# A change to a kernel

A Trainium2 kernel in raw Bass. Each change is traced through the code before it is run; then its result is given, and at the end why.

## The inputs

From the reference program:

~~~python
kernel_name = 'mk_flamingo_gated_d2_seqx_r4_41f237'
~~~

The reference program's inputs, by name, type and shape:

~~~text
x: float32 [2, 1024, 256]
ctx_1024: float32 [2, 77, 256]
fside_BxSxS2_0: float32 [2, 1024, 77]
g_xattn: float32 [2]
g_ffn: float32 [2]
L0_xattn_w_q: float32 [256, 256]
L0_xattn_w_k: float32 [256, 256]
L0_xattn_w_v: float32 [256, 256]
L0_xattn_w_o: float32 [256, 256]
L0_ffn_w1: float32 [1024, 256]
L0_ffn_w2: float32 [256, 1024]
L1_xattn_Wq: float32 [256, 256]
L1_xattn_bq: float32 [256]
L1_xattn_Wk: float32 [256, 256]
L1_xattn_bk: float32 [256]
L1_xattn_Wv: float32 [256, 256]
L1_xattn_bv: float32 [256]
L1_xattn_Wo: float32 [256, 256]
L1_xattn_bo: float32 [256]
L1_xattn_distance_scaling: float32 []
L1_ffn_router_w: float32 [8, 256]
L1_ffn_router_b: float32 [8]
L1_ffn_w1: float32 [8, 256, 1024]
L1_ffn_b1: float32 [8, 1024]
L1_ffn_w2: float32 [8, 1024, 256]
L1_ffn_b2: float32 [8, 256]
L1_ffn_gamma: float32 [256]
L1_ffn_beta: float32 [256]
~~~

## The kernel

This version passes the check below. Parts that the changes do not touch are left out, as marked.

~~~python
import numpy as np
from contextlib import ExitStack
import concourse.bass as bass
from concourse import mybir
F32, F16 = mybir.dt.float32, mybir.dt.float16
ALU = mybir.AluOpType
ACT = mybir.ActivationFunctionType
AX = mybir.AxisListType
B, S, D, H, KEYS, HID = 2, 1024, 256, 16, 77, 1024
HD = D // H
N = B * S
NT = N // 128
UR = 256
NU = N // UR
UPB = NU // B
DK = D // 128
FK = HID // 128
HH = H // 2
TPH = 5
KR = -(-HH * KEYS // TPH)
KC = KR * TPH
# ... lines 22 to 24 left out
SLOTS = max(VHN)
SX = 16.0
SW = 16.0
SY = SX * SW
SK = 16.0
SSC = SY * SK / HD ** -0.5
SM = 1024.0
SV = 64.0
SONE = SV / SX
SHIFT = 8.0
MAGIC = 1.5 * 2.0 ** 23
EPS = 1e-5
def build(nc, io):
    es = ExitStack()
    with es:
        def sb(name, shape, dt=F32):
            return es.enter_context(nc.sbuf_tensor(name, shape, dt))
        def sem(name):
            return es.enter_context(nc.semaphore(name))
# ... lines 44 to 47 left out
        ones16 = sb("ones16", [1, 128], F16)
        hmask = sb("hmask", [128, HH], F16)
# ... lines 50 to 52 left out
        xs = sb("xs", [128, NT, D])
        ctxT = sb("ctxT", [128, DK, B * KEYS])
        wraw = {}
        wspace = sb("wspace", [128, 2, 4, DK, D])
        space = sb("space", [128, 4 * HID])
        for l in (0, 1):
            for w in "qkvo":
                wraw[l, w] = wspace[:, l, "kvqo".index(w), :, :]
        whl = {}
        for l in (0, 1):
            for w in "qo":
                whl[l, w] = [sb(f"w{w}{l}_{p}", [128, DK, D], F16) for p in ("hi", "lo")]
        tw_raw = sb("tw_raw", [128, 2, DK * HID])
        tw1_raw = tw_raw[:, 0, :].rearrange("p (c n) -> p c n", c=DK)
        tw2_raw = tw_raw[:, 1, :].rearrange("p (c n) -> p c n", c=FK)
        tw1 = sb("tw1", [128, DK, HID], F16)
        tw2 = sb("tw2", [128, FK, D], F16)
        ew1_raw = space[:, 0:2 * HID].rearrange("p (c n) -> p c n", c=DK)
        ew2_raw = space[:, 2 * HID:].rearrange("p (c n) -> p c n", c=FK)
# ... lines 72 to 78 stand in the diff
        rows = [sb(f"rows_{p}", [1, 2, D], F16) for p in ("hi", "lo")]
        NSC = 5
        row = space[0:1, NT * KEYS + N:NT * KEYS + N + NSC + 2 * D]
        bc = sb("bc", [128, NSC + 2 * D])
# ... lines 83 to 85 left out
        dcol = sb("dcol", [128, 1])
        epsc = sb("epsc", [128, 4]); mhalf = sb("mhalf", [128, 2])
        distN = space[:, 0:NT * KEYS].rearrange("p (t k) -> p t k", k=KEYS)
        distT = space[0:KEYS, NT * KEYS:NT * KEYS + N]
        bN = sb("bN", [128, NT, KEYS], F16)
        bT = [sb(f"bT_{p}", [KEYS, N], F16) for p in ("hi", "lo")]
        k32 = sb("k32", [128, DK, B * KEYS])
        ksp = [sb(f"ksp_{p}", [128, DK, B * KEYS], F16) for p in ("hi", "lo")]
        v32 = sb("v32", [KEYS, B, D])
        vsp = [sb(f"vsp_{p}", [KEYS, B, D + HD], F16) for p in ("hi", "lo")]
        kt = [[sb(f"kt_{p}", [128, DK, B, KC], F16) for p in ("hi", "lo")]] * 2
        vo = [sb("vo", [KR, B, 2, TPH, SLOTS, VW], F16)] * 2
        vlo = [sb("vlo", [KR, B, 2, TPH, SLOTS, HD], F16)] * 2
        wsum = sb("wsum", [128, 2]); ws = sb("ws", [128, 2]); wrs = sb("wrs", [128, 2]); ws127 = sb("ws127", [128, 2])
        xT = [sb(f"xT_{p}", [128, DK, N], F16) for p in ("hi", "lo")]
        q = [sb(f"q_{p}", [128, 2, DK, UR], F16) for p in ("hi", "lo")]
        mx = sb("mx", [128, 2, 2, H]); m32 = sb("m32", [128, 2, H])
        mhl = sb("mhl", [128, 2, 2, 2 * H], F16)
        mT = sb("mT", [2 * H, 2, UR], F16)
        p32 = sb("p32", [KR, 4, 2, UR])
        pp = [sb(f"pp_{p}", [128, 2 * 2 * TPH * UR], F16) for p in ("hi", "lo")]
# ... lines 107 to 109 left out
        oT = [sb(f"oT_{p}", [128, 2, DK, UR], F16) for p in ("hi", "lo")]
# ... lines 111 to 117 left out
        hqT = wspace[:, 1].rearrange("p a b c -> p (a b c)").bitcast(F16).rearrange("p (a j c r) -> p a j c r", a=2, j=2, c=FK)
        eh32 = h32[:, :, :].rearrange("p a (b c r) -> p (a b) c r", b=2, c=2)
        ehT = [t[:, 0:2 * FK * UR].rearrange("p (a c r) -> p a c r", a=2, c=FK) for t in pp]
        y32, xgb = [hq1[:, i, :].rearrange("p (a j d) -> p a j d", a=2, j=2) for i in (0, 1)]
        ps = [es.enter_context(nc.psum_tensor(f"ps{i}", [128, 512], F32)) for i in range(2)]
        psD2 = es.enter_context(nc.psum_tensor("psD", [128, 2, 512], F32))
# ... lines 124 to 126 left out
        psD = [psD2[:, i, :] for i in range(2)]
        def hps(n):
            return (psD2, psBE)[n % 2][:, :, :].rearrange("p b c -> p (b c)")
        def hTps(j):
            return (psT[0], psQ)[j][:, :].bitcast(F16)[:, 0:FK * 128].rearrange("p (c r) -> p c r", c=FK)
        def eps_(n):
            return (psD2[:, 0, :], psD2[:, 1, :], psBE[:, 0, :], psBE[:, 1, :])[n % 4]
        d_x = [sem(f"d_x{u}") for u in range(NU)]
        d_ctx = sem("d_ctx"); d_row = sem("d_row"); d_col = sem("d_col")
        d_w = {k: sem(f"d_w{k[1]}{k[0]}") for k in wraw}
        d_tw1 = sem("d_tw1"); d_tw2 = sem("d_tw2"); d_ew1 = sem("d_ew1"); d_ew2 = sem("d_ew2")
        d_dist = sem("d_dist")
        d_out = [sem(f"d_out{i}") for i in (0, 1)]
        s_const = sem("s_const")
        s_bcp = sem("s_bcp"); s_bc = sem("s_bc"); s_gate = sem("s_gate"); s_gsc = sem("s_gsc")
# ... lines 142 to 148 stand in the diff
        n_dve, n_act, n_pool = [0], [0], [0]
        s_var = sem("s_var"); s_rs = sem("s_rs")
        class Stage:
            def __init__(self, tag, names):
                self.s = {n: sem(f"{n}_{tag}") for n in names.split()}
            def __getitem__(self, n):
                return self.s[n]
        A = [Stage(f"a{l}", "pq pm pmT psc ppv poT pwo pxT qhi qlo mx ms mTc exp phi plo norm oTh oTl res xn q1 xTh xTl")
             for l in (0, 1)]
        F = Stage("f0", "pm1 phT pm2 pxT gelu amax q1 hq hTc hTd res xn xTh xTl")
        E = Stage("f1", "pm1 pm2 relu hhi hlo y var xgb out")
        L0 = Stage("l0", "xn pxT xTh xTl")
        C_ONES, C_ID, C_HMASK, C_SEL, C_VM, C_MIND, C_ID16, C_IDM, C_ALL = range(1, 10)
        def ge(eng, s, n):
            if n > 0:
                eng.wait_ge(s, n)
        def parts(tile, u):
            return [t[:, :, u * UR:(u + 1) * UR] for t in tile]
        block = es.enter_context(nc.Block())
# ... lines 168 to 173 stand in the diff
            for l in (0, 1):
# ... lines 175 to 187 stand in the diff
            sp.dma_start(ew2_raw[:, :, :], io["ew2"][0].rearrange("(c p) n -> p c n", p=128)).then_inc(d_ew2, 16)
            for u in range(NU):
                sp.wait_ge(E["out"], u + 1)
                sp.dma_start(io["out"][u * UR:(u + 1) * UR, :].rearrange("(t p) d -> p t d", p=128),
                             y32[:, u % 2, :, :]).then_inc(d_out[u % 2], 16)
            for i in (0, 1):
                sp.wait_ge(d_out[i], 16 * NU // 2)
        @block.gpsimd
        def _(pool):
            def link(i):
                n_pool[0] += 1
                i.then_inc(c_pool, 1)
                pool.wait_ge(c_pool, n_pool[0])
            def diag(t, v):
                link(nc.gpsimd.memset(t[:, :], 0.0))
                nc.gpsimd.affine_select(out=t[:, :], in_=t[:, :], compare_op=ALU.not_equal, fill=v, base=0,
                                        pattern=[[-1, 128]], channel_multiplier=1).then_inc(s_const, 1)
            def keys_low(l):
                pool.wait_ge(s_ks, l + 1)
                for c in range(DK):
                    for b in range(B):
                        i = nc.gpsimd.tensor_tensor(
                            kt[l][1][:, c, b, 0:HH * KEYS].rearrange("p (h k) -> p h k", h=HH),
                            ksp[1][:, c:c + 1, b * KEYS:(b + 1) * KEYS].to_broadcast([128, HH, KEYS]),
                            hmask[:, :].unsqueeze(2).to_broadcast([128, HH, KEYS]), ALU.mult)
                i.then_inc(s_ktl, 1)
# ... lines 214 to 219 stand in the diff
            link(nc.gpsimd.memset(hmask[:, :], 1.0))
            link(nc.gpsimd.affine_select(out=hmask[:, :], in_=hmask[:, :], compare_op=ALU.is_ge, fill=0.0, base=0,
                                         pattern=[[-HD, HH]], channel_multiplier=1))
            nc.gpsimd.affine_select(out=hmask[:, :], in_=hmask[:, :], compare_op=ALU.is_ge, fill=0.0, base=HD - 1,
                                    pattern=[[HD, HH]], channel_multiplier=-1).then_inc(s_const, 1)
            rsqrt(0)
            link(nc.gpsimd.memset(sel[:, :], 0.0))
            selv = sel[:, 0:HH * KEYS].rearrange("p (h k) -> p h k", h=HH)
            link(nc.gpsimd.affine_select(out=selv, in_=selv, compare_op=ALU.not_equal, fill=SM, base=0,
                                         pattern=[[0, HH], [-1, KEYS]], channel_multiplier=1))
            rsqrt(1)
            for p in (0, 1):
                nc.gpsimd.memset(kt[0][p][:, :, :, HH * KEYS:KC], 0.0)
            nc.gpsimd.memset(vsp[0][:, :, D:D + HD], 0.0)
            nc.gpsimd.memset(vsp[1][:, :, D:D + HD], 0.0).then_inc(s_const, 1)
# ... lines 235 to 244 left out
            i.then_inc(s_const, 1)
# ... lines 246 to 249 left out
            for hf in (0, 1):
                v = mind[:, hf, 0:HH * KEYS].rearrange("p (h k) -> p h k", h=HH)
                for part in (0, 1):
                    i = nc.gpsimd.affine_select(out=v, in_=v, compare_op=ALU.not_equal, fill=-SM,
                                                base=-(HH * hf + H * part), pattern=[[-1, HH], [0, KEYS]],
                                                channel_multiplier=1)
                    if (hf, part) != (1, 1):
                        link(i)
# ... lines 258 to 266 stand in the diff
                link(nc.gpsimd.tensor_scalar(raw, raw, MAGIC, 1.0, ALU.subtract, ALU.min))
                nc.gpsimd.tensor_scalar(w, raw, -1.0, None, ALU.max).then_inc(s_tw, 1)
            def plo_unit(l, u):
                a = A[l]
# ... lines 271 to 276 left out
            for s in range(NU + 3):
# ... lines 278 to 280 left out
                if 0 <= s - 1 < NU:
                    plo_unit(0, s - 1)
                if 3 <= s < 7:
# ... lines 284 to 292 stand in the diff
                if 0 <= s - 1 < NU:
                    plo_unit(1, s - 1)
                if 0 <= s - 3 < NU:
                    rsqrt(3 * NU + s - 3)
            for u in range(NU):
                pool.wait_ge(A[1]["res"], u + 1)
                ge(pool, E["out"], u - 1)
                for j in (0, 1):
                    i = nc.gpsimd.tensor_tensor(xgb[:, u % 2, j, :], xs[:, 2 * u + j, :], gb[:, :], ALU.add)
# ... lines 302 to 304 left out
        def _(act):
            a_ = nc.scalar.activation
            act.dma_start(row[:, 0:2], io["g_xattn"]).then_inc(d_row, 16)
            act.dma_start(row[:, 2:4], io["g_ffn"]).then_inc(d_row, 16)
            act.dma_start(row[:, 4:5], io["dscale"]).then_inc(d_row, 16)
            act.dma_start(row[:, NSC:NSC + D], io["gamma"]).then_inc(d_row, 16)
            act.dma_start(row[:, NSC + D:], io["beta"]).then_inc(d_row, 16)
            act.dma_start(bq_c[:, :], io["bq"]).then_inc(d_col, 16)
            act.dma_start(bk_c[:, :], io["bk"]).then_inc(d_col, 16)
            act.dma_start(b1_c[:, :], io["b1"]).then_inc(d_col, 16)
# ... lines 315 to 324 stand in the diff
                a_(whl[0, w][0][:, :, :], wraw[0, w][:, :, :], ACT.Copy, scale=SW).then_inc(s_sph, 1)
                xT_hi(L0, u, psT[0])
            act.wait_ge(s_bc, 1)
            a_(gate[:, :], bc[:, 0:4], ACT.Tanh).then_inc(s_gate, 1)
            def setup(s, r):
                if s < 3 and r == 4:
                    xT_hi(L0, 2 * s + 2, psT[0])
                if s == 0 and r < 2:
                    raw, w, d = ((tw1_raw, tw1, d_tw1), (tw2_raw, tw2, d_tw2))[r]
                    act.wait_ge(d, 16)
                    a_(w[:, :, :], raw[:, :, :], ACT.Abs, accum_out=wsum[:, r:r + 1]).then_inc(s_abs, 1)
                if s in (2, 3) and r in (1, 2, 4, 5):
                    i = {1: 0, 2: 1, 4: 2, 5: 3}[r]
                    if s == 2 and i == 0:
                        act.wait_ge(s_ws, 1)
                        act.wait_ge(s_const, C_ALL)
                    k = s - 2
                    raw = tw_raw[:, k, i * 512:(i + 1) * 512]
# ... lines 343 to 361 stand in the diff
                raw, w, d = ((ew1_raw, ew1, d_ew1), (ew2_raw, ew2, d_ew2))[s - 2]
                if r == 1:
                    act.wait_ge(d, 16)
                n = w[0].shape[1] // 2
                i = r // 3
                a_(w[0][:, i * n:(i + 1) * n, :], raw[:, i * n:(i + 1) * n, :], ACT.Copy, scale=SW).then_inc(s_sph, 1)
            def attn_slot(l, s):
                a = A[l]
                u = s
                if u < NU:
                    act.wait_ge(a["pq"], u + 1)
                    ge(act, a["psc"], 5 * (u - 1))
                    for c in range(DK):
                        if l == 0:
                            i = a_(q[0][:, u % 2, c, :], psQ[:, c * UR:(c + 1) * UR], ACT.Copy)
                        else:
                            i = a_(q[0][:, u % 2, c, :], psQ[:, c * UR:(c + 1) * UR], ACT.Identity, bias=bqs[:, c:c + 1])
                    i.then_inc(a["qhi"], 1)
                u = s - 1
                if 0 <= u < NU:
                    act.wait_ge(a["pmT"], u + 1)
                    ge(act, a["psc"], 5 * (u - 1))
                    a_(mT[:, u % 2, :], psT[1][0:2 * H, 0:UR // 2].bitcast(F16), ACT.Copy).then_inc(a["mTc"], 1)
                u = s - 3
                if 0 <= u < NU:
                    act.wait_ge(a["poT"], u + 1)
                    ge(act, a["pwo"], u - 1)
                    a_(oT[0][:, u % 2, :, :], psT[0][:, :].rearrange("p (c r) -> p c r", c=DK),
                       ACT.Copy).then_inc(a["oTh"], 1)
                for r in range(6):
# ... lines 392 to 397 left out
                    if r < 5 and 0 <= u < NU:
                        act.wait_ge(a["psc"], n + 1)
                        ge(act, a["plo"], n - 3)
                        a_(p32[:, n % 4, :, :], psD[n % 2][0:KR, :].rearrange("p (t r) -> p t r", t=2),
                           ACT.Exp, scale=1.0 / SSC).then_inc(a["exp"], 1)
                    if r > 0 and 0 <= u < NU:
# ... lines 404 to 406 left out
                        a_(ph[:, u % 2, 2 * r - 2:2 * r, :], p32[:, n % 4, :, :], ACT.Copy).then_inc(a["phi"], 1)
                    u = s - 4
                    if r == 5 and l == 0 and 0 <= u < NU:
                        act.wait_ge(a["xn"], 2 * u + 1)
                        for j in (0, 1):
                            i = a_(xn[:, u % 2, j, :], xn[:, u % 2, j, :], ACT.Identity, scale=am[:, 2, j:j + 1],
                                   bias=epsc[:, 3:4])
                        i.then_inc(a["q1"], 1)
                u = s - 4
                if 0 <= u < NU:
                    if l == 0:
                        act.wait_ge(a["pxT"], u + 1)
                        a_(xT[0][:, :, u * UR:(u + 1) * UR],
                           psT[1][:, 0:256].bitcast(F16).rearrange("p (c r) -> p c r", c=DK),
                           ACT.Copy).then_inc(a["xTh"], 1)
                    else:
                        xT_hi(a, u)
            def ternary_slot(s):
                f = F
                u = s
                if u < NU:
                    for j in (0, 1):
# ... lines 429 to 432 left out
                        a_(h32[:, j, :], hps(n), ACT.Gelu, scale=dq1[:, n:n + 1]).then_inc(f["gelu"], 1)
                    for j in (0, 1):
# ... lines 435 to 437 left out
                        a_(hq1[:, j, :], h32[:, j, :], ACT.Identity, scale=ham[:, j, 2:3], bias=epsc[:, 3:4]).then_inc(f["q1"], 1)
                u = s - 1
                if 0 <= u < NU:
                    act.wait_ge(f["phT"], 2 * u + 1)
                    ge(act, f["pm2"], u - 1)
                    a_(hqT[:, u % 2, 0, :, :], hTps(0), ACT.Copy).then_inc(f["hTc"], 1)
# ... lines 444 to 446 left out
            def expert_slot(s):
# ... lines 448 to 451 left out
                if u < NU:
                    for r in range(4):
# ... lines 454 to 456 left out
                        for i2 in (0, 1):
                            c = 2 * r + i2
                            i = a_(eh32[:, n % 4, i2, :], eps_(n)[:, i2 * UR:(i2 + 1) * UR], ACT.Relu,
                                   scale=1.0 / SW, bias=b1s[:, c:c + 1])
                        i.then_inc(e["relu"], 1)
            for s in range(NU + 2):
# ... lines 463 to 468 stand in the diff
            attn_slot(0, NU + 3)
            for s in range(2, NU + 1):
                ternary_slot(s)
# ... lines 472 to 484 left out
        def _(dve):
            v = nc.vector
            def link(i):
                n_dve[0] += 1
                i.then_inc(c_dve, 1)
                dve.wait_ge(c_dve, n_dve[0])
            def stats(n, src, eps=EPS):
                for j in (0, 1):
                    i = v.bn_stats(st[:, n % 4, j, :], src[:, j, :])
# ... lines 494 to 497 left out
                v.tensor_scalar(lns[:, n % 4, 0, :], mv[:, n % 4, :, 1], eps, None, ALU.add).then_inc(s_var, 1)
            def refine(n, scale):
                g = lns[:, n % 4, :, :]
                dve.wait_ge(s_rs, n + 1)
                link(v.tensor_tensor(g[:, 2, :], g[:, 1, :], g[:, 1, :], ALU.mult))
                link(v.tensor_tensor(g[:, 3, :], g[:, 0, :], g[:, 2, :], ALU.mult))
                link(v.tensor_scalar(g[:, 4, :], g[:, 3, :], -0.5 * scale, 1.5 * scale, ALU.mult, ALU.add))
                link(v.tensor_tensor(g[:, 5, :], g[:, 4, :], g[:, 1, :], ALU.mult))
                return g[:, 5, :]
            def apply(n, out, src, r):
                for j in (0, 1):
                    i = v.tensor_scalar(out[:, j, :], src[:, j, :], mv[:, n % 4, j, 0:1], r[:, j:j + 1],
                                        ALU.subtract, ALU.mult)
                return i
            def xT_lo(stage, u, bank=psT[1]):
# ... lines 513 to 540 stand in the diff
                b = step - 1
                for hf in (0, 1):
                    dve.wait_ge(s_vop, 4 * l + 2 * b + hf + 1)
                    for p in (0, 1):
                        src = psD2[0:KR, hf, p * 240:(p + 1) * 240].rearrange("p (t s d) -> p t s d", t=TPH, s=SLOTS)
                        i = v.tensor_tensor((vo, vlo)[p][l][:, b, hf, :, :, 0:HD], src,
                                            vm[:, :, :].unsqueeze(3).to_broadcast([KR, TPH, SLOTS, HD]), ALU.mult)
                    i.then_inc(s_vo, 1)
                    v.tensor_scalar(vo[l][:, b, hf, :, :, HD], vm[:, :, :], SM * SONE, None, ALU.mult).then_inc(s_vo, 1)
            def ln0_stats(u):
                dve.wait_ge(d_x[u], 16)
                stats(u, xs[:, 2 * u:2 * u + 2, :])
            def ln0_apply(u, r):
                ge(dve, L0["pxT"], u - 1)
                apply(u, xn[:, u % 2, :, :], xs[:, 2 * u:2 * u + 2, :], r).then_inc(L0["xn"], 1)
            def split_low(k, raw, hl):
                dve.wait_ge(s_sph, k)
                v.scalar_tensor_tensor(hl[1][:, :, :], raw[:, :, :], SW, hl[0][:, :, :],
                                       ALU.mult, ALU.subtract).then_inc(s_spl, 1)
            ln0_stats(0)
# ... lines 561 to 567 stand in the diff
            dve.wait_ge(s_bcp, 1)
            v.tensor_copy(bc[:, 0:512], psG[:, 0:512])
            v.tensor_copy(bc[:, 512:], psQ[:, 0:NSC + 2 * D - 512]).then_inc(s_bc, 1)
            ln0_stats(2)
# ... lines 572 to 582 left out
                    xT_lo(L0, 2 * s + 2, psT[0])
            def small_columns():
                dve.wait_ge(s_gate, 1)
                dve.wait_ge(s_bc, 1)
# ... lines 587 to 592 stand in the diff
                v.tensor_scalar(rows_s[:, :, :], rows_raw[:, :, :], SY, None, ALU.mult)
                link(v.tensor_scalar(dcol[:, :], bc[:, 4:5], -1.0, None, ALU.mult))
                link(v.tensor_tensor(dcol[:, :], dcol[:, :], bc[:, 4:5], ALU.max))
                link(v.tensor_scalar(dcol[:, :], dcol[:, :], -SX, None, ALU.mult))
                link(v.tensor_copy(rows[0][:, :, :], rows_s[:, :, :]))
                v.tensor_tensor(rows[1][:, :, :], rows_s[:, :, :], rows[0][:, :, :], ALU.subtract).then_inc(s_gsc, 1)
            def ternary_scales():
                dve.wait_ge(s_wsp, 1)
                link(v.tensor_scalar(ws[:, :], psG[:, 0:2], 1.0 / (D * HID), EPS, ALU.mult, ALU.max))
                v.tensor_scalar(ws127[:, :], ws[:, :], 1.0 / 127.0, None, ALU.mult)
                v.reciprocal(wrs[:, :], ws[:, :]).then_inc(s_ws, 1)
            def ternary_round(i):
                raw, w = [t[:, :, :].rearrange("p c n -> p (c n)")[:, i * 512:(i + 1) * 512] for t in (tw2_raw, tw2)]
# ... lines 606 to 614 stand in the diff
                c = slice(i * w[0].shape[1] // 2, (i + 1) * w[0].shape[1] // 2)
                dve.wait_ge(s_sph, 4 + 2 * k + i + 1)
                v.scalar_tensor_tensor(w[1][:, c, :], raw[:, c, :], SW, w[0][:, c, :], ALU.mult,
                                       ALU.subtract).then_inc(s_spl, 1)
            def next_input(l, u, guess0, step):
                a = A[l]
                x_u = xs[:, 2 * u:2 * u + 2, :]
# ... lines 622 to 633 left out
                elif step == 3 and l == 0:
# ... lines 635 to 637 left out
                    v.tensor_scalar(dq1[:, 2 * u:2 * u + 2], am[:, 1, :], ws127[:, 0:1], None, ALU.mult)
                    v.tensor_scalar(am[:, 2, :], am[:, 3, :], 127.0, None, ALU.mult).then_inc(a["xn"], 1)
                elif step == 5 and l == 0:
                    dve.wait_ge(a["q1"], u + 1)
                    v.tensor_scalar(xq[:, u % 2, :, :], xn[:, u % 2, :, :], MAGIC, None, ALU.subtract).then_inc(a["xn"], 1)
            def attn_slot(l, s, guess0):
                a = A[l]
                u = s
                if u < NU:
                    dve.wait_ge(a["qhi"], u + 1)
                    for c in range(DK):
                        if l == 0:
                            i = v.tensor_tensor(q[1][:, u % 2, c, :], psQ[:, c * UR:(c + 1) * UR], q[0][:, u % 2, c, :], ALU.subtract)
                        else:
                            i = v.scalar_tensor_tensor(q[1][:, u % 2, c, :], psQ[:, c * UR:(c + 1) * UR], bqs[:, c:c + 1],
                                                       q[0][:, u % 2, c, :], ALU.add, ALU.subtract)
# ... lines 654 to 659 left out
                for r in range(6):
                    j, k = divmod(r, 3)
# ... lines 662 to 668 left out
                    if l == 0 and s < 3:
                        ln0_steps(s, r)
                    if 0 <= s - 4 < NU:
# ... lines 672 to 677 stand in the diff
                if u < NU:
                    dve.wait_ge(a["mx"], 6 * u + 6)
                    ge(dve, a["pmT"], u - 1)
                    link(v.tensor_scalar(m32[:, :, :], mx[:, u % 2, :, :], 1.0 / SM, -SHIFT * SSC / SM, ALU.mult, ALU.add))
# ... lines 682 to 684 left out
                if 0 <= u < NU:
                    x_u = xs[:, 2 * u:2 * u + 2, :]
                    dve.wait_ge(a["pwo"], u + 1)
                    v.scalar_tensor_tensor(x_u, psG[:, :].rearrange("p (j d) -> p j d", j=2), gsc[:, l:l + 1], x_u,
                                           ALU.mult, ALU.add).then_inc(a["res"], 1)
# ... lines 690 to 693 left out
                if 0 <= u < NU:
                    for j in (0, 1):
# ... lines 696 to 699 left out
                        v.tensor_tensor(o32[:, u % 2, j, :].rearrange("p (h d) -> p h d", h=H), bank[:, :, 0:HD],
                                        rec[:, j, :].unsqueeze(2).to_broadcast([128, H, HD]), ALU.mult).then_inc(a["norm"], 1)
# ... lines 702 to 704 left out
            def ternary_slot(s):
                f = F
                u = s
                if u < NU:
                    for j in (0, 1):
                        n = 2 * u + j
                        g = ham[:, j, :]
                        dve.wait_ge(f["gelu"], n + 1)
# ... lines 713 to 717 left out
                        v.tensor_scalar(g[:, 2:3], g[:, 3:4], 127.0, None, ALU.mult).then_inc(f["amax"], 1)
                    for j in (0, 1):
# ... lines 720 to 722 left out
                        v.tensor_scalar(hq[:, u % 2, j, :], hq1[:, j, :], MAGIC, None, ALU.subtract).then_inc(f["hq"], 1)
# ... lines 724 to 746 left out
            def expert_slot(s):
# ... lines 748 to 758 left out
                if 0 <= u < NU:
# ... lines 760 to 763 left out
                    v.scalar_tensor_tensor(y, xnk[:, 2 * u:2 * u + 2, :], SY / SX, psG[:, :].rearrange("p (j d) -> p j d", j=2),
                                           ALU.mult, ALU.add).then_inc(e["y"], 1)
# ... lines 766 to 769 left out
                    link(v.tensor_tensor(y, y, gg[:, :].unsqueeze(1).to_broadcast([128, 2, D]), ALU.mult))
                    dve.wait_ge(e["xgb"], u + 1)
                    v.tensor_tensor(y, y, xgb[:, u % 2, :, :], ALU.add).then_inc(e["out"], 1)
            for s in range(NU + 2):
# ... lines 774 to 776 left out
                if s == 0:
                    split_low(2, wraw[0, "o"], whl[0, "o"])
                    dve.wait_ge(s_const, C_VM)
                    for i in range(3):
                        tables_v(0, i)
# ... lines 782 to 801 stand in the diff
            for s in range(2, NU + 2):
                attn_slot(1, s, 3 * NU)
            expert_slot(0)
# ... lines 805 to 810 left out
        def _(pe):
            mm, tr = nc.tensor.matmul, nc.tensor.transpose
            def x_transposes(src, done, bank=psT[1]):
                for j in (0, 1):
                    for c in range(DK):
                        i = tr(bank[:, c * UR + j * 128:c * UR + j * 128 + 128], src[:, j, c * 128:(c + 1) * 128], id32[:, :])
                i.then_inc(done, 1)
            def tables_kv(l):
                pe.wait_ge(d_ctx, 16)
                pe.wait_ge(d_w[l, "k"], 16)
                if l == 1:
                    pe.wait_ge(A[0]["exp"], 5 * NU)
                for c in range(DK):
                    for k in range(DK):
                        i = mm(psD[0][:, c * 256:c * 256 + B * KEYS], wraw[l, "k"][:, k, c * 128:(c + 1) * 128],
                               ctxT[:, k, :], start=(c == 0 and k == 0), stop=(c == k == DK - 1))
                i.then_inc(s_kp, 1)
                pe.wait_ge(d_w[l, "v"], 16)
                if l == 1:
                    pe.wait_ge(d_col, 16 * 6)
                for b in range(B):
                    o = psD[1][0:KEYS, b * D:(b + 1) * D]
                    for k in range(DK):
                        i = mm(o, ctxT[:, k, b * KEYS:(b + 1) * KEYS], wraw[l, "v"][:, k, :],
                               start=(b == 0 and k == 0), stop=(b == 1 and k == DK - 1 and l == 0))
                    if l == 1:
                        i = mm(o, ones32[0:1, 0:KEYS], bv_r[:, :], start=False, stop=(b == 1))
                i.then_inc(s_vp, 1)
# ... lines 839 to 845 stand in the diff
                    for p in (0, 1):
                        for t in range(TPH):
                            h0 = hf * HH + VH0[t]
                            i = mm(psD2[0:KR, hf, p * 240 + t * 48:p * 240 + t * 48 + 48], sel[:, t * KR:(t + 1) * KR],
                                   vsp[p][:, b, h0 * HD:(h0 + SLOTS) * HD], start=(p == 0 and t == 0), stop=(p == 1 and t == TPH - 1))
                    i.then_inc(s_vop, 1)
# ... lines 852 to 856 left out
            tables_kv(0)
            pe.wait_ge(s_const, C_ID)
# ... lines 859 to 863 left out
            def scores(l, u, r):
                a, b = A[l], u // UPB
                if r == 0:
# ... lines 867 to 869 left out
                    if u == 0:
                        pe.wait_ge(s_ktl, l + 1)
                        pe.wait_ge(s_vo, 8 * l + 8)
                n = 5 * u + r
                ge(pe, a["exp"], n - 1)
                for k in (0, 1):
                    hf, t = divmod(2 * r + k, TPH)
                    o = psD[n % 2][0:KR, k * UR:(k + 1) * UR]
                    c = slice(t * KR, (t + 1) * KR)
# ... lines 879 to 885 left out
                i.then_inc(a["psc"], 1)
# ... lines 887 to 957 left out
            def attn_slot(l, s):
# ... lines 959 to 963 left out
                    if 0 <= u < NU:
                        pe.wait_ge(a["ms"], u + 1)
                        ge(pe, a["xTh"], u - 3)
                        if l == 1:
                            ge(pe, a["xTl"], u - 3)
                            if u < 2:
                                pe.wait_ge(F["xTl"], NU - 1 + u)
                        if l == 0 and u == 0:
                            pe.wait_ge(s_const, C_ALL)
# ... lines 973 to 1004 left out
                    if 0 <= u < NU:
# ... lines 1006 to 1008 left out
                        if l == 0:
                            for j in (0, 1):
                                for c in range(DK):
                                    i = tr(psT[1][:, (c * UR + j * 128) // 2:(c * UR + j * 128) // 2 + 64].bitcast(F16),
# ... lines 1013 to 1015 left out
                            ge(pe, a["xTl"], u)
                            x_transposes(xnk[:, 2 * u:2 * u + 2, :], a["pxT"])
            def before(l, u):
# ... lines 1019 to 1029 stand in the diff
                    pe.wait_ge(s_abs, 2)
                    mm(psG[:, 0:2], ones32[:, :], wsum[:, :], start=True, stop=True).then_inc(s_wsp, 1)
            def ternary_slot(s):
                f = F
# ... lines 1034 to 1042 stand in the diff
                if u < NU:
                    for j in (0, 1):
                        n = 2 * u + j
                        pe.wait_ge(A[0]["xTh"], u + 1)
                        ge(pe, f["gelu"], n - 1)
# ... lines 1048 to 1053 left out
                if 0 <= u < NU:
                    for j in (0, 1):
# ... lines 1056 to 1058 left out
                        for c in range(FK):
# ... lines 1060 to 1062 left out
                if 0 <= u < NU:
                    pe.wait_ge(f["xn"], u + 1)
                    pe.wait_ge(A[0]["xTh"], NU)
# ... lines 1066 to 1069 left out
                if 0 <= u < NU:
# ... lines 1071 to 1073 left out
                    for j in (0, 1):
                        for c in range(FK):
# ... lines 1076 to 1078 left out
            def expert_slot(s):
                e = E
                if s == 0:
                    pe.wait_ge(s_spl, 8)
                    pe.wait_ge(A[1]["norm"], 2 * NU)
                if s == 1:
                    pe.wait_ge(A[1]["res"], NU)
                u = s
                if u < NU:
                    xh, xl = parts(xT, u)
                    pe.wait_ge(A[1]["xTl"], u + 1)
                    for r in range(4):
                        n = 4 * u + r
                        ge(pe, e["relu"], n - 3)
                        for i2 in (0, 1):
                            c = slice((2 * r + i2) * 128, (2 * r + i2 + 1) * 128)
                            for k in range(DK):
                                for x_, w_ in ((xh, 0), (xl, 0), (xh, 1)):
                                    i = mm(eps_(n)[:, i2 * UR:(i2 + 1) * UR], ew1[w_][:, k, c], x_[:, k, :],
# ... lines 1098 to 1101 left out
                if 0 <= u < NU:
                    pe.wait_ge(e["hlo"], 4 * u + 4)
                    ge(pe, e["y"], u)
                    for j in (0, 1):
                        o = psG[:, j * D:(j + 1) * D]
                        for p in (0, 1):
                            mm(o, ones16[:, :], rows[p][:, 1, :], start=(j == 0 and p == 0), stop=False)
                        for c in range(FK):
                            for x_, w_ in ((0, 0), (0, 1), (1, 0)):
                                i = mm(o, ehT[x_][:, u % 2, c, j * 128:(j + 1) * 128], ew2[w_][:, c, :], start=False,
                                       stop=(j == 1 and c == FK - 1 and x_ == 1))
                    i.then_inc(e["pm2"], 1)
            for s in range(NU + 2):
                attn_slot(0, s)
                if s == 0:
                    for b in range(B):
# ... lines 1118 to 1125 stand in the diff
            attn_slot(0, NU + 3)
# ... lines 1127 to 1132 stand in the diff
            ternary_slot(NU + 2)
            for s in range(2, NU + 2):
                attn_slot(1, s)
# ... lines 1136 to 1141 left out
_OUT = ((B, S, D), "float32")
def kernel(**inputs):
# ... lines 1144 to 1146 left out
    arrays = {
        "x": a["x"].reshape(N, D),
        "ctxT": a["ctx_1024"].reshape(B * KEYS, D).T,
        "distN": a["fside_BxSxS2_0"].reshape(N, KEYS),
        "distT": a["fside_BxSxS2_0"].reshape(N, KEYS).T,
# ... lines 1152 to 1159 left out
        "b1": a["L1_ffn_b1"][0].reshape(FK, 128).T, "b2": a["L1_ffn_b2"][0:1],
# ... lines 1161 to 1164 left out
    io = {k: nc.dram_tensor(f"in_{k}", v.shape, mybir.dt.from_np(v.dtype), kind="ExternalInput").ap()
          for k, v in arrays.items()}
    io["out"] = nc.dram_tensor("out_0", (N, D), F32, kind="ExternalOutput").ap()
# ... lines 1168 to 1170 left out
~~~

## The check

Each version is built for the chip and then run in the instruction-level simulator with its race detector on. The run must end, and the outputs must be finite and agree with the reference within bounds. A version can fail by a data race, a semaphore race, a deadlock, NaN or inf, wrong values, a read of memory that it has not written, or a refusal by the build. The simulator fills memory that was never written with NaN and refuses most reads of bytes that still belong to an earlier tile.

## Change 1, to the kernel above

~~~diff
--- before.py
+++ after.py
@@ -72,7 +72,7 @@
         ew1 = [sb(f"ew1_{p}", [128, DK, HID], F16) for p in ("hi", "lo")]
         ew2 = [sb(f"ew2_{p}", [128, FK, D], F16) for p in ("hi", "lo")]
         bq_c = sb("bq_c", [128, DK]); bk_c = sb("bk_c", [128, DK]); b1_c = sb("b1_c", [128, FK])
-        bqs = sb("bqs", [128, DK]); b1s = sb("b1s", [128, FK])
+        bqs = sb("bqs", [128, DK]); bks = sb("bks", [128, DK]); b1s = sb("b1s", [128, FK])
         bv_r = sb("bv_r", [1, D])
         rows_raw = sb("rows_raw", [1, 2, D])
         rows_s = rows_raw
@@ -142,7 +142,7 @@
         s_abs = sem("s_abs"); s_wsp = sem("s_wsp"); s_ws = sem("s_ws"); s_tw = sem("s_tw"); s_tr = sem("s_tr")
         s_spl = sem("s_spl")
         s_sph = sem("s_sph")
-        s_kp = sem("s_kp"); s_ks = sem("s_ks"); s_vp = sem("s_vp"); s_v = sem("s_v")
+        s_kp = sem("s_kp"); s_ks = sem("s_ks"); s_k32 = sem("s_k32"); s_v32 = sem("s_v32"); s_vp = sem("s_vp"); s_v = sem("s_v")
         s_vop = sem("s_vop"); s_vo = sem("s_vo"); s_kt = sem("s_kt"); s_ktl = sem("s_ktl")
         s_ln = sem("s_ln"); s_bt = sem("s_bt"); s_bias = sem("s_bias")
         c_dve = sem("c_dve"); c_act = sem("c_act"); c_pool = sem("c_pool")
@@ -168,6 +168,7 @@
         @block.sync
         def _(sp):
             sp.dma_start(xs[:, 0:2, :], io["x"][0:UR, :].rearrange("(t p) d -> p t d", p=128)).then_inc(d_x[0], 16)
+            sp.dma_start(xs[:, 2:4, :], io["x"][UR:2 * UR, :].rearrange("(t p) d -> p t d", p=128)).then_inc(d_x[1], 16)
             sp.dma_start(ctxT[:, :, :], io["ctxT"].rearrange("(c p) k -> p c k", p=128)).then_inc(d_ctx, 16)
             wname = {(0, "k"): "wk0", (0, "v"): "wv0", (0, "q"): "wq0", (0, "o"): "wo0",
                      (1, "k"): "wk1", (1, "v"): "wv1", (1, "q"): "wq1", (1, "o"): "wo1"}
@@ -175,13 +176,13 @@
                 for w in "kvqo":
                     sp.dma_start(wraw[l, w][:, :, :], io[wname[l, w]].rearrange("(c p) n -> p c n", p=128)).then_inc(d_w[l, w], 16)
                 if l == 0:
-                    for u in range(1, NU):
+                    for u in range(2, NU):
                         sp.dma_start(xs[:, 2 * u:2 * u + 2, :],
                                      io["x"][u * UR:(u + 1) * UR, :].rearrange("(t p) d -> p t d", p=128)).then_inc(d_x[u], 16)
+                    sp.dma_start(distN[:, :, :], io["distN"].rearrange("(t p) k -> p t k", p=128)).then_inc(d_dist, 16)
+                    sp.dma_start(distT[:, :], io["distT"]).then_inc(d_dist, 16)
                     sp.dma_start(tw1_raw[:, :, :], io["tw1"].rearrange("(c p) n -> p c n", p=128)).then_inc(d_tw1, 16)
                     sp.dma_start(tw2_raw[:, :, :], io["tw2"].rearrange("(c p) n -> p c n", p=128)).then_inc(d_tw2, 16)
-            sp.dma_start(distN[:, :, :], io["distN"].rearrange("(t p) k -> p t k", p=128)).then_inc(d_dist, 16)
-            sp.dma_start(distT[:, :], io["distT"]).then_inc(d_dist, 16)
             sp.wait_ge(F["hq"], 2 * NU)
             sp.wait_ge(F["amax"], 2 * NU)
             sp.dma_start(ew1_raw[:, :, :], io["ew1"][0].rearrange("(c p) n -> p c n", p=128)).then_inc(d_ew1, 16)
@@ -214,6 +215,8 @@
             def rsqrt(n):
                 pool.wait_ge(s_var, n + 1)
                 nc.gpsimd.tensor_tensor(lns[:, n % 4, 1, :], lns[:, n % 4, 0, :], mhalf[:, :], ALU.pow).then_inc(s_rs, 1)
+            nc.gpsimd.memset(epsc[:, 1:2], 1e-9)
+            nc.gpsimd.memset(epsc[:, 3:4], MAGIC)
             link(nc.gpsimd.memset(mhalf[:, :], -0.5))
             nc.gpsimd.memset(ones32[:, :], 1.0).then_inc(s_const, 1)
             diag(id32, 1.0)
@@ -258,9 +261,7 @@
             i.then_inc(s_const, 1)
             diag(id16, 1.0)
             diag(idm, SM)
-            nc.gpsimd.memset(ones16[:, :], 1.0)
-            nc.gpsimd.memset(epsc[:, 1:2], 1e-9)
-            nc.gpsimd.memset(epsc[:, 3:4], MAGIC).then_inc(s_const, 1)
+            nc.gpsimd.memset(ones16[:, :], 1.0).then_inc(s_const, 1)
             def ternary_round(i):
                 raw, w = [t[:, :, :].rearrange("p c n -> p (c n)")[:, i * 512:(i + 1) * 512] for t in (tw1_raw, tw1)]
                 pool.wait_ge(s_tr, i + 1)
@@ -284,9 +285,10 @@
                     ternary_round(s - 3)
                 if 0 <= s - 3 < NU:
                     rsqrt(NU + s - 3)
-                if s == NU + 1:
+            for u in range(NU):
+                if u == 1:
+                    pool.wait_ge(A[0]["psc"], 5 * NU)
                     keys_low(1)
-            for u in range(NU):
                 rsqrt(2 * NU + u)
             pool.wait_ge(s_gsc, 1)
             for s in range(NU + 4):
@@ -315,10 +317,24 @@
             act.dma_start(bv_r[:, :], io["bv"]).then_inc(d_col, 16)
             act.dma_start(rows_raw[:, 0, :], io["bo"]).then_inc(d_col, 16)
             act.dma_start(rows_raw[:, 1, :], io["b2"]).then_inc(d_col, 16)
+            def tables_kv(l):
+                act.wait_ge(s_kp, l + 1)
+                ge(act, s_ks, l)
+                for c in range(DK):
+                    src = psD[0][:, c * 256:c * 256 + B * KEYS]
+                    if l == 0:
+                        i = a_(k32[:, c, :], src, ACT.Copy, scale=SK)
+                    else:
+                        i = a_(k32[:, c, :], src, ACT.Identity, scale=SK, bias=bks[:, c:c + 1])
+                i.then_inc(s_k32, 1)
+                act.wait_ge(s_vp, l + 1)
+                ge(act, s_v, l)
+                a_(v32[:, :, :], psD[1][0:KEYS, :].rearrange("p (b d) -> p b d", b=B), ACT.Copy, scale=SV).then_inc(s_v32, 1)
             def xT_hi(stage, u, bank=psT[1]):
                 act.wait_ge(stage["pxT"], u + 1)
                 a_(xT[0][:, :, u * UR:(u + 1) * UR], bank[:, :].rearrange("p (c r) -> p c r", c=DK),
                    ACT.Copy).then_inc(stage["xTh"], 1)
+            tables_kv(0)
             for u in (0, 1):
                 w = "qo"[u]
                 act.wait_ge(d_w[0, w], 16)
@@ -343,19 +359,19 @@
                     a_(raw, raw, ACT.Identity, scale=wrs[:, k:k + 1], bias=epsc[:, 3:4]).then_inc(s_tr, 1)
                 t = slice(r // 3 * NT // 2, (r // 3 + 1) * NT // 2)
                 c = slice(r // 3 * N // 2, (r // 3 + 1) * N // 2)
+                if s == 0 and r == 2:
+                    act.wait_ge(s_const, C_ONES)
+                    act.wait_ge(d_dist, 32)
+                    a_(distN[:, :, :], distN[:, :, :], ACT.Ln, bias=epsc[:, 1:2]).then_inc(s_ln, 1)
+                    a_(distT[:, :], distT[:, :], ACT.Ln, bias=epsc[0:KEYS, 1:2]).then_inc(s_ln, 1)
                 if s == 4 and r in (1, 4):
-                    act.wait_ge(d_dist, 32)
-                    a_(distN[:, t, :], distN[:, t, :], ACT.Ln, bias=epsc[:, 1:2]).then_inc(s_ln, 1)
-                if s == 5 and r in (1, 4):
-                    a_(distT[:, c], distT[:, c], ACT.Ln, bias=epsc[0:KEYS, 1:2]).then_inc(s_ln, 1)
-                if s == 6 and r in (1, 4):
-                    act.wait_ge(s_ln, 4)
+                    act.wait_ge(s_ln, 2)
                     act.wait_ge(s_gsc, 1)
                     a_(bN[:, t, :], distN[:, t, :], ACT.Copy, scale=dcol[:, 0:1])
-                if s == 7 and r in (1, 4):
+                if s == 5 and r in (1, 4):
                     a_(bT[0][:, c], distT[:, c], ACT.Copy, scale=dcol[0:KEYS, 0:1]).then_inc(s_bt, 1)
-                if s in (5, 6) and r == 3:
-                    w = "qo"[s - 5]
+                if s in (4, 5) and r == 3:
+                    w = "qo"[s - 4]
                     act.wait_ge(d_w[1, w], 16)
                     a_(whl[1, w][0][:, :, :], wraw[1, w][:, :, :], ACT.Copy, scale=SW).then_inc(s_sph, 1)
             def expert_weights(s, r):
@@ -463,6 +479,8 @@
                 attn_slot(0, s)
                 if s < 3:
                     xT_hi(L0, 2 * s + 3, psT[0])
+                if s == NU:
+                    tables_kv(1)
             ternary_slot(0)
             attn_slot(0, NU + 2)
             ternary_slot(1)
@@ -513,28 +531,22 @@
                 dve.wait_ge(stage["xTh"], u + 1)
                 v.tensor_tensor(xT[1][:, :, u * UR:(u + 1) * UR], bank[:, :].rearrange("p (c r) -> p c r", c=DK),
                                 xT[0][:, :, u * UR:(u + 1) * UR], ALU.subtract).then_inc(stage["xTl"], 1)
-            def tables_k(l):
-                dve.wait_ge(s_kp, l + 1)
-                for c in range(DK):
-                    if l == 0:
-                        i = v.tensor_scalar(k32[:, c, :], psD[0][:, c * 256:c * 256 + B * KEYS], SK, None, ALU.mult)
-                    else:
-                        i = v.tensor_scalar(k32[:, c, :], psD[0][:, c * 256:c * 256 + B * KEYS], bk_c[:, c:c + 1], SK,
-                                            ALU.add, ALU.mult)
-                link(i)
+            def split_keys(l):
+                dve.wait_ge(s_k32, l + 1)
+                ge(dve, s_ktl, l)
                 link(v.tensor_copy(ksp[0][:, :, :], k32[:, :, :]))
                 v.tensor_tensor(ksp[1][:, :, :], k32[:, :, :], ksp[0][:, :, :], ALU.subtract).then_inc(s_ks, 1)
-                for c in range(DK):
-                    for b in range(B):
-                        i = v.tensor_tensor(
-                            kt[l][0][:, c, b, 0:HH * KEYS].rearrange("p (h k) -> p h k", h=HH),
-                            ksp[0][:, c:c + 1, b * KEYS:(b + 1) * KEYS].to_broadcast([128, HH, KEYS]),
-                            hmask[:, :].unsqueeze(2).to_broadcast([128, HH, KEYS]), ALU.mult)
-                i.then_inc(s_kt, 1)
+            def keys_high(l, i):
+                c, b = divmod(i, B)
+                if l == 1 and i == 0:
+                    dve.wait_ge(A[0]["psc"], 5 * NU)
+                v.tensor_tensor(kt[l][0][:, c, b, 0:HH * KEYS].rearrange("p (h k) -> p h k", h=HH),
+                                ksp[0][:, c:c + 1, b * KEYS:(b + 1) * KEYS].to_broadcast([128, HH, KEYS]),
+                                hmask[:, :].unsqueeze(2).to_broadcast([128, HH, KEYS]), ALU.mult).then_inc(s_kt, 1)
             def tables_v(l, step):
                 if step == 0:
-                    dve.wait_ge(s_vp, l + 1)
-                    link(v.tensor_scalar(v32[:, :, :], psD[1][0:KEYS, :].rearrange("p (b d) -> p b d", b=B), SV, None, ALU.mult))
+                    dve.wait_ge(s_v32, l + 1)
+                    ge(dve, s_vop, 4 * l)
                     link(v.tensor_copy(vsp[0][:, :, 0:D], v32[:, :, :]))
                     v.tensor_tensor(vsp[1][:, :, 0:D], v32[:, :, :], vsp[0][:, :, 0:D], ALU.subtract).then_inc(s_v, 1)
                     return
@@ -561,7 +573,9 @@
             ln0_stats(1)
             ln0_apply(0, refine(0, SX))
             dve.wait_ge(s_const, C_HMASK)
-            tables_k(0)
+            split_keys(0)
+            for i in range(4):
+                keys_high(0, i)
             split_low(1, wraw[0, "q"], whl[0, "q"])
             xT_lo(L0, 0, psT[0])
             ln0_apply(1, refine(1, SX))
@@ -587,6 +601,7 @@
                 dve.wait_ge(d_col, 16 * 6)
                 v.tensor_scalar(gsc[:, :], gate[:, :], 1.0 / SY, None, ALU.mult)
                 v.tensor_scalar(bqs[:, :], bq_c[:, :], SY, None, ALU.mult)
+                v.tensor_scalar(bks[:, :], bk_c[:, :], SK, None, ALU.mult)
                 v.tensor_scalar(b1s[:, :], b1_c[:, :], SX, None, ALU.mult)
                 v.tensor_scalar(gg[:, :], bc[:, NSC:NSC + D], gate[:, 3:4], None, ALU.mult)
                 v.tensor_scalar(gb[:, :], bc[:, NSC + D:], gate[:, 3:4], None, ALU.mult)
@@ -606,9 +621,10 @@
                 dve.wait_ge(s_tr, 4 + i + 1)
                 link(v.tensor_scalar(raw, raw, MAGIC, 1.0, ALU.subtract, ALU.min))
                 v.tensor_scalar(w, raw, -1.0, None, ALU.max).then_inc(s_tw, 1)
-            def bias_low():
-                dve.wait_ge(s_bt, 2)
-                v.scalar_tensor_tensor(bT[1][:, :], distT[:, :], dcol[0:KEYS, 0:1], bT[0][:, :], ALU.mult,
+            def bias_low(i):
+                c = slice(i * N // 2, (i + 1) * N // 2)
+                dve.wait_ge(s_bt, i + 1)
+                v.scalar_tensor_tensor(bT[1][:, c], distT[:, c], dcol[0:KEYS, 0:1], bT[0][:, c], ALU.mult,
                                        ALU.subtract).then_inc(s_bias, 1)
             def expert_weights_low(k, i):
                 raw, w = ((ew1_raw, ew1), (ew2_raw, ew2))[k]
@@ -672,6 +688,10 @@
                         next_input(l, s - 4, guess0, r)
                     if l == 0 and s == 4 and 1 <= r < 5:
                         ternary_round(r - 1)
+                    if l == 0 and s in (6, 7) and r == 4:
+                        bias_low(s - 6)
+                    if l == 0 and s in (5, 6) and r == 1:
+                        split_low(s - 2, wraw[1, "qo"[s - 5]], whl[1, "qo"[s - 5]])
                     if l == 1 and s in (3, 4) and r in (2, 5):
                         expert_weights_low(s - 3, r // 3)
                 u = s
@@ -782,20 +802,21 @@
                 if s == 1:
                     ternary_scales()
                     small_columns()
-                if s == NU:
-                    bias_low()
-                    split_low(3, wraw[1, "q"], whl[1, "q"])
-                    split_low(4, wraw[1, "o"], whl[1, "o"])
-                    tables_k(1)
-            for i in range(3):
-                tables_v(1, i)
             ternary_slot(0)
             attn_slot(0, NU + 2, NU)
             ternary_slot(1)
             attn_slot(0, NU + 3, NU)
             for s in range(2, NU + 1):
                 ternary_slot(s)
+                if s == 2:
+                    split_keys(1)
+                if 3 <= s < 7:
+                    keys_high(1, s - 3)
+                if s == 7:
+                    tables_v(1, 0)
             attn_slot(1, 0, 3 * NU)
+            for i in (1, 2):
+                tables_v(1, i)
             ternary_slot(NU + 1)
             attn_slot(1, 1, 3 * NU)
             ternary_slot(NU + 2)
@@ -839,7 +860,9 @@
             def tables_vo(l, b):
                 if b == 0:
                     pe.wait_ge(s_const, C_SEL)
-                    pe.wait_ge(s_ks, l + 1)
+                    pe.wait_ge(s_k32, l + 1)
+                    if l == 1:
+                        pe.wait_ge(F["gelu"], 2 * NU)
                     pe.wait_ge(s_v, l + 1)
                 for hf in (0, 1):
                     ge(pe, s_vo, 8 * l + 4 * b + 2 * hf - 2)
@@ -1019,11 +1042,11 @@
                 pe.wait_ge((L0, F)[l]["xTl"], u + 1)
                 if u == 0:
                     pe.wait_ge(s_spl, (1, 4)[l])
-                    pe.wait_ge(s_kt, l + 1)
+                    pe.wait_ge(s_kt, 4 * l + 4)
                     if l == 0:
                         pe.wait_ge(s_bc, 1)
                     else:
-                        pe.wait_ge(s_bias, 1)
+                        pe.wait_ge(s_bias, 2)
                         pe.wait_ge(F["hTd"], NU)
                         pe.wait_ge(F["gelu"], 2 * NU)
                 if u == 1 and l == 0:
@@ -1034,9 +1057,8 @@
                 if s == 0:
                     pe.wait_ge(s_tw, 8)
                     pe.wait_ge(A[0]["norm"], 2 * NU)
-                    pe.wait_ge(s_v, 2)
-                    pe.wait_ge(s_ks, 2)
-                    pe.wait_ge(s_vo, 16)
+                    pe.wait_ge(s_k32, 2)
+                    pe.wait_ge(s_v32, 2)
                 if s == 2:
                     pe.wait_ge(A[0]["res"], NU)
                 u = s
@@ -1118,8 +1140,6 @@
                         tables_vo(0, b)
                 if s == NU:
                     tables_kv(1)
-            for b in range(B):
-                tables_vo(1, b)
             ternary_slot(0)
             attn_slot(0, NU + 2)
             ternary_slot(1)
@@ -1127,6 +1147,8 @@
             for s in range(2, NU + 1):
                 ternary_slot(s)
             attn_slot(1, 0)
+            for b in range(B):
+                tables_vo(1, b)
             ternary_slot(NU + 1)
             attn_slot(1, 1)
             pe.wait_ge(A[1]["mTc"], 1)
~~~

### Trace

1. Hunks, in order.
 - `bks` [128, 2] F32 is added. Semaphores `s_k32`, `s_v32` are added.
 - SP: `xs[:, 2:4]` loads second, and the loop starts at u=2. `distN`/`distT` loads move ahead of `tw1`.
 - Pool: the `epsc` memsets move to the front and `ones16` takes the last `s_const` increment. `keys_low(1)` moves into the `rsqrt(2 * NU + u)` loop at u=1.
 - ACT: `tables_kv` evacuates psD[0] and psD[1] into `k32`, `v32`. `Ln` moves to s=0, `bN` to s=4, `bT` to s=5, layer-1 `whl` to s=4, 5.
 - DVE: `tables_k` splits into `split_keys` and `keys_high`; `tables_v` loses its evacuation; `bks` is computed; `bias_low` becomes halves at s=6, 7; `split_low(3)`, `split_low(4)` move to s=5, 6; the layer-1 tables move into the ternary phase.
 - PE: `tables_vo` waits `s_k32`, `gelu`; `before` waits `s_kt` 4/8 and `s_bias` 2; `ternary_slot(0)` waits `s_k32`, `s_v32`; `tables_vo(1, b)` moves after `attn_slot(1, 0)`.

2. Loads. `d_x[1]` still gets one +16, since `range(2, NU)` excludes u=1. Within `space`, distN occupies columns 0 to 1231, distT 1232 to 3279, row 3280 to 3796, so an early dist load does not hit `row`. SP has no wait ahead of these loads, so ACT's `wait_ge(d_dist, 32)` in slot 0 can be met.

3. Constants. Does a reader see unwritten `epsc`? The `Ln` waits `s_const` 1, incremented by the `ones32` memset, which follows both `epsc` memsets on Pool. The Trainium skill says each Pool core takes its share in order and that completion needs all eight cores, so that increment covers them. The count to `C_ALL` is still 9: one increment moved from `epsc` to `ones16` in the same place. Closed.

4. Layer-0 tables. PE `tables_kv(0)` raises `s_kp` to 1, then `s_vp` to 1; ACT copies psD[0] (`s_k32`=1) and psD[1] (`s_v32`=1). PE may still write psD[1] while ACT reads psD[0], but these are different 2 KiB banks. Next on psD2, `tables_vo(0, 0)` waits `s_k32` 1 and `s_v` 1; `s_v` follows DVE's wait on `s_v32`. Both banks are therefore read out before they are rewritten.
 DVE `split_keys(0)` waits `s_k32` 1, links `ksp[0]`, and four `keys_high` calls bring `s_kt` to 4, which `4 * l + 4` expects. No ACT wait in this stretch depends on a later DVE step: PE's first call needs only DMAs. Closed.

5. Layer-1 evacuation, slot NU=8. PE waits `exp` 40 before writing psD. ACT finishes `attn_slot(0, 8)` first, then waits `s_kp` 2; PE calls `tables_kv(1)` after its own slot 8. `ge(act, s_ks, 1)` and `ge(act, s_v, 1)` protect the old `k32`, `v32`.
 Who writes `bks` first? DVE in `small_columns`, before `s_gsc`; ACT already waited `act.wait_ge(s_gsc, 1)` in slot 4. The value SK*x + SK*bk equals the old (x + bk)*SK. ACT may read PSUM and write SBUF fp32, so the operands are legal.
 PE then writes psD2 through `hps(0)` in `ternary_slot(0)`, after `s_k32` 2 and `s_v32` 2. The dropped `s_vo` 16 is not needed there because `tables_vo(1)` no longer precedes it.

6. Bias. `Ln` increments `s_ln` twice, and `bN` waits 2. `bT` halves raise `s_bt` to 1 and 2 in slot 5; `bias_low(0)`, `bias_low(1)` run at DVE slots 6, 7, where `0 <= s - 4 < NU` holds (2, 3). `s_bias` ends at 2, as PE expects. `bN` precedes `bT` on ACT, so PE's wait covers it. The `ew1`/`ew2` loads that overwrite `space` wait `amax` 16, issued by DVE after `bias_low`.

7. Weights. `s_sph` becomes 3 at ACT slot 4 and 4 at slot 5; DVE waits 3 in slot 5 and 4 in slot 6. `s_spl` reaches 4 for `before(1, 0)`. `hqT` aliases wspace[:, 1]: its first writer waits `phT`, which comes after the DVE splits and, on ACT, after both `tables_kv(1)` waits on PE. Nothing reads raw layer-1 weights late.

8. Could `keys_low(1)` stop Pool? At u=0 Pool does `rsqrt(16)`, then waits `psc` 40 and `s_ks` 2. DVE reaches `split_keys(1)` only after `ternary_slot(2)`. If that slot refined entry 17, both would block. PE waits `A[0]["res"]` NU at s=2, just when psG is first reused by `pm2`, and the last ternary slot is NU+2, so unit u's `pm2` sits at slot u+2. DVE's exact offsets are left out, but unit 1's residual needs `pm2` of unit 1, in slot 3. Slot 2 needs at most entry 16, which Pool has served. No cycle follows from the printed lines.

9. Reused key buffers. `kt` is one pair for both layers. `keys_high(1, 0)` waits `psc` 40 and `keys_low(1)` does too, so layer-0 score reads are over. `ksp` is overwritten after `ge(dve, s_ktl, 1)`, so Pool's layer-0 read is over; DVE's own earlier reads are covered by the `link` waits that DVE passes in between. The zero padding past HH * KEYS survives. `keys_high(1)` runs at s=3..6, giving `s_kt` 8.

10. Layer-1 value tables. `tables_v(1, 0)` at s=7 waits `s_v32` 2 and `s_vop` 4, so PE has read the old `vsp`. It raises `s_v` to 2. PE, after `attn_slot(1, 0)`, waits `s_k32` 2, `gelu` 16, `s_v` 2. Gelu count 16 is reached in ACT's slot 7, and it frees psD2 from `hps`.
 Bank trips: (b=0, hf=0) waits `s_vo` 6, hf=1 waits 8, (b=1, hf=0) waits 10, hf=1 waits 12. DVE adds two per half from 8, so each bank is consumed before reuse.
 `vo`, `vlo` are also shared by both layers. DVE writes them after `s_vop` 5; those matmuls follow all layer-0 `ppv` matmuls on PE, and matmuls complete in order. Closed.

11. Queue order. PE runs `attn_slot(1, 0)`, `tables_vo`, `ternary_slot(9)`, `attn_slot(1, 1)`; DVE runs `attn_slot(1, 0)`, `tables_v` 1 and 2, `ternary_slot(9)`, `attn_slot(1, 1)`. They match. `before(1, 0)` needs `hTd` 8, `s_kt` 8, `s_bias` 2, all earlier on DVE. `scores(1, 0, 0)` waits `s_ktl` 2 and `s_vo` 16; the latter comes from tables already ahead of it. ACT's tail order is left out but is not edited.

12. Space and semaphores: `bks` adds 8 bytes per partition; two semaphores join roughly 130 named ones, below the 256 on the core, of which some are reserved. Legal on the count.

13. No fault was met. The riskiest new access is PE's layer-1 `tables_vo` write to psD2, closed by `pe.wait_ge(F["gelu"], 2 * NU)`; the `kt` overwrite is closed by `psc` 40. Residual doubt lies in the omitted ternary offsets and aliases. The forecast is a pass.

Verdict before the run: it passes the check (chance of passing: 86 in 100).

### Result

The version passed the check.

## Why change 1 passed

A near version read memory that it had not written, or went out of bounds:

~~~text
RuntimeError: Attempt to read data for sbuf tensor epsc (id: 50) accessed memory that's uninitialized
~~~

From that version to this one:

~~~diff
--- before.py
+++ after.py
@@ -216,4 +216,6 @@
                 pool.wait_ge(s_var, n + 1)
                 nc.gpsimd.tensor_tensor(lns[:, n % 4, 1, :], lns[:, n % 4, 0, :], mhalf[:, :], ALU.pow).then_inc(s_rs, 1)
+            nc.gpsimd.memset(epsc[:, 1:2], 1e-9)
+            nc.gpsimd.memset(epsc[:, 3:4], MAGIC)
             link(nc.gpsimd.memset(mhalf[:, :], -0.5))
             nc.gpsimd.memset(ones32[:, :], 1.0).then_inc(s_const, 1)
@@ -260,7 +262,5 @@
             diag(id16, 1.0)
             diag(idm, SM)
-            nc.gpsimd.memset(ones16[:, :], 1.0)
-            nc.gpsimd.memset(epsc[:, 1:2], 1e-9)
-            nc.gpsimd.memset(epsc[:, 3:4], MAGIC).then_inc(s_const, 1)
+            nc.gpsimd.memset(ones16[:, :], 1.0).then_inc(s_const, 1)
             def ternary_round(i):
                 raw, w = [t[:, :, :].rearrange("p c n -> p (c n)")[:, i * 512:(i + 1) * 512] for t in (tw1_raw, tw1)]
@@ -361,4 +361,5 @@
                 c = slice(r // 3 * N // 2, (r // 3 + 1) * N // 2)
                 if s == 0 and r == 2:
+                    act.wait_ge(s_const, C_ONES)
                     act.wait_ge(d_dist, 32)
                     a_(distN[:, :, :], distN[:, :, :], ACT.Ln, bias=epsc[:, 1:2]).then_inc(s_ln, 1)
~~~

The change moves the distance `Ln` forward to ACT's slot 0: under `if s == 0 and r == 2:` it runs `a_(distN[:, :, :], distN[:, :, :], ACT.Ln, bias=epsc[:, 1:2])`. That bias column is filled by a Pool memset, and ACT is ordered with Pool only through a semaphore.

In the near version `nc.gpsimd.memset(epsc[:, 1:2], 1e-9)` stood near the end of Pool's constants, and directly before the early `Ln` stood only `act.wait_ge(d_dist, 32)`, which speaks of DMAs. The message, "sbuf tensor epsc ... uninitialized", names the buffer but not the reader; of the `epsc` reads printed, the `Ln` is the only one that the change moved ahead of `act.wait_ge(s_const, C_ALL)`.

Here both `epsc` memsets lead Pool's work, ahead of `nc.gpsimd.memset(ones32[:, :], 1.0).then_inc(s_const, 1)`, and ACT runs `act.wait_ge(s_const, C_ONES)`, with `C_ONES` equal to 1. The early memsets are the deciding half: the wait alone, with the memsets left late, would not cover them, while ACT's earlier `act.wait_ge(s_bc, 1)` already stands behind DVE's `dve.wait_ge(s_const, C_HMASK)`. The rule comes from the code and the message. The Trainium skill's GPSIMD page adds that an instruction completes only when all eight cores are done and that each core takes its share in order, so the `ones32` increment covers the earlier memsets of the same partitions.

Before the change, the `Ln` ran at `s == 4`, after `act.wait_ge(s_const, C_ALL)` at `s == 2`.

On a chip. No chip run of this version is shown, and a pass in the simulator leaves that open.

The trace in hindsight. The forecast was right. Step 3 decided it: the `epsc` memsets precede the `ones32` increment, and the `Ln` waits 1; the near run shows what happens otherwise. Recounted: `s_kt` 4 and 8, `s_vo` 6, 8, 10, 12, `s_spl` 4, columns 1232, 3280 and 3796 hold.

Step 7 holds: `hqT` covers `wspace[:, 1]`, all four layer-1 weights, and ACT first writes it in `ternary_slot(1)`, after its own `tables_kv(1)` has waited `s_kp` 2 and `s_vp` 2, PE's signals that the k and v matmuls are done.

Step 8's pool-deadlock closure rested on left-out ternary offsets; the pass settles that doubt in the simulator. Step 12's semaphore total was an estimate.

To carry over. When an activation is moved earlier, check each constant it reads, its bias column included: the constant's writer must precede the increment that the reader waits for, and a DMA wait on the main input does not cover it where, as here, the issuing engine has no wait ahead of the load.
